# A change to a kernel

A Trainium2 kernel in raw Bass. Each change is traced through the code before it is run; then its result is given, and at the end why.

## The inputs

The reference program's inputs, by name, type and shape:

~~~text
x: float32 [4, 256, 128]
ctx_1024: float32 [4, 256, 128]
g_xattn: float32 [1]
g_ffn: float32 [1]
L0_ffn_router_w: float32 [8, 128]
L0_ffn_actor_w1: float32 [50, 128]
L0_ffn_actor_b1: float32 [50]
L0_ffn_actor_w2: float32 [6, 50]
L0_ffn_actor_b2: float32 [6]
L0_ffn_gate_w: float32 [8, 336, 128]
L0_ffn_up_w: float32 [8, 336, 128]
L0_ffn_down_w: float32 [8, 128, 336]
~~~

## The kernel

This version passes the check below. Parts that the changes do not touch are left out, as marked.

~~~python
from contextlib import ExitStack
import concourse.bass as bass
from concourse import mybir
BATCH, ROWS, DIM = 4, 256, 128
EXPERTS, INNER, MAX_K, ACTOR = 8, 336, 6, 50
P = 128
TILES = BATCH * ROWS // P
HALVES = ROWS // P
DIRS = 2
PROBLEMS = DIRS * BATCH
LANE_COLS = 32
LANES = ROWS // LANE_COLS
QUAD = 32
QUADS = P // QUAD
PAIR = PROBLEMS // QUADS
LAG = 2
GROUP = 8
RING = 4 * GROUP
SKEW = LAG * (LANES - 1)
STEPS = P + SKEW
GROUPS = -(-STEPS // GROUP)
FIRST_TURN = 7
BLOCK = 8
BLOCKS = P // BLOCK
CHUNK_ENDS = [64, 112, 128]
CHUNKS = len(CHUNK_ENDS)
SLOT = QUAD // PAIR
D_PROBLEM = ROWS * P
D_SIZE = PROBLEMS * D_PROBLEM
M_PAD = 16
M_ROW = 2 * (M_PAD + P + 16)
M_LANE = LANE_COLS * M_ROW - 2 * LAG
M_PROBLEM = LANES * M_LANE
M_SIZE = PROBLEMS * M_PROBLEM + 2 * M_ROW
SUB = 112
SUBS = INNER // SUB
HALF_TOKENS = BATCH * P
FAR = 1e30
LABEL = 1.0 / 1024
ACTOR_PAD = 64
TURN_BANK = [7, 3]
MAP_BANKS = 6
DOWN_LAG = 3
POOL_LOWS = 8
SCALE_FIRST = (0, HALVES * EXPERTS - 2)
UNITS = HALVES * EXPERTS
V_TOTAL = UNITS * SUBS
V_SCORES = 7
def v_wide(u):
    return max(SUBS * u + DOWN_LAG + 1, V_SCORES + 1 + u)
def v_scale(u):
    if u == UNITS - 2:
        return V_TOTAL - 1
    return max(SUBS * u + DOWN_LAG + 3, V_SCORES + 2 + u)
def v_part(h):
    return v_scale((h + 1) * EXPERTS - 2) + (2 if h == HALVES - 1 else 3)
def v_turn(h):
    return v_scale((h + 1) * EXPERTS - 1) + (0 if h == HALVES - 1 else 2)
def adds(u):
    return u - u // EXPERTS - (u + 1) // EXPERTS
C_IDENT, C_DIAG, C_BATCH, C_EARLIER, C_ORDER, C_FIRST, C_MINE, C_PICK, C_LANE = 0, 128, 144, 272, 336, 344, 345, 349, 357
C_TURN = C_LANE + 12 * LANES
C_WIDTH = C_TURN + P
H_IDENT, H_LABEL, H_TWICE, H_TWICE2, H_TWICE4 = 0, 128, 384, 640, 896
H_WIDTH = 1152
def build(nc, x_tok, ctx_t, ctx_blk, gates, w_gate, w_up, w_down, w_router, w_a1, b_a1, w_a2, b_a2,
          const32, const16, const_meet, dist_dram, mask_dram, out):
    F32, F16, F32R = mybir.dt.float32, mybir.dt.float16, mybir.dt.float32r
    ALU, ACT, AX = mybir.AluOpType, mybir.ActivationFunctionType, mybir.AxisListType
    with ExitStack() as stack:
        def sb(name, shape, dtype=F32):
            return stack.enter_context(nc.sbuf_tensor(name, shape, dtype))
        def sem(name):
            return stack.enter_context(nc.semaphore(name))
        x = sb("x", [P, TILES, DIM])
        c32 = sb("c32", [P, C_WIDTH])
        c16 = sb("c16", [P, H_WIDTH], F16)
# ... lines 78 to 92 left out
        with nc.sbuf_tensor("gu_w", [P, EXPERTS, 2, INNER], F32) as gu_w, \
                nc.sbuf_tensor("dn_w", [SUB, EXPERTS, SUBS * DIM], F32) as dn_w:
# ... lines 95 to 103 left out
        alignment = ExitStack()
        def sb(name, shape, dtype=F32):
            return alignment.enter_context(nc.sbuf_tensor(name, shape, dtype))
        KT = sb("KT", [P, HALVES, PROBLEMS, P, 2], F16)
        ctxb = sb("ctxb", [P, BLOCK, DIM])
        ctx_part = sb("ctx_part", [P, BLOCK, DIM], F32R)
        ctx_hi = sb("ctx_hi", [P, BLOCK, BATCH, DIM], F32R)
        ctx_lo = sb("ctx_lo", [P, BLOCK, BATCH, DIM], F32R)
        early = ExitStack()
        def sb(name, shape, dtype=F32):
            return early.enter_context(nc.sbuf_tensor(name, shape, dtype))
        ctxT = sb("ctxT", [P, BATCH * ROWS])
        ctxsq = sb("ctxsq", [P, BATCH * ROWS])
        xnT = sb("xnT", [P, DIRS, TILES * P])
        DT = sb("DT", [P, HALVES * DIRS, BATCH, P])
        Dk = sb("Dk", [P, LANE_COLS, STEPS])
        ring = sb("ring", [P, RING, LANE_COLS + 1])
        mring = sb("mring", [P, RING, LANE_COLS])
        minus = sb("minus", [P, P])
        K = sb("K", [P, LANE_COLS, STEPS + 2, 2], F16)
        cheapest = sb("cheapest", [PROBLEMS, 1])
        top_place = sb("top_place", [PROBLEMS, 1])
        early.close()
        def sb(name, shape, dtype=F32):
            return alignment.enter_context(nc.sbuf_tensor(name, shape, dtype))
        notleft = sb("notleft", [P, BLOCK, ROWS], F16)
        up = sb("up", [P, BLOCK, ROWS], F16)
        exit2 = sb("exit2", [P, BLOCK, ROWS], F16)
        upsum = sb("upsum", [P, BLOCK, ROWS], F16)
        lab = sb("lab", [P, 2, ROWS + 1], F16)
        lab_t = sb("lab_t", [P, ROWS], F16)
        lab_e = sb("lab_e", [P, ROWS], F16)
# ... lines 136 to 143 left out
        def sb(name, shape, dtype=F32):
            return stack.enter_context(nc.sbuf_tensor(name, shape, dtype))
# ... lines 146 to 170 left out
        bank = [stack.enter_context(nc.psum_tensor(f"bank{i}", [P, 512], F32)) for i in range(8)]
        x_in, ctx_in, c32_in, c16_in, ctxb_in = map(sem, ("x_in", "ctx_in", "c32_in", "c16_in", "ctxb_in"))
        gates_in, weights_in, router_in = map(sem, ("gates_in", "weights_in", "router_in"))
        cleared = sem("cleared")
        ring_clear = sem("ring_clear")
        dve_step = sem("dve_step")
# ... lines 177 to 182 left out
        dot_psum, sqdist_ready, dist_ready = map(sem, ("dot_psum", "sqdist_ready", "dist_ready"))
        dist_stored = [sem(f"dist_stored_{h}") for h in range(HALVES)]
        lane_in = [sem(f"lane_in_{lane}") for lane in range(LANES)]
        turned_ready = sem("turned_ready")
        bb_psum, table_in, ends_psum, met, traced_ready = map(sem, ("bb_psum", "table_in", "ends_psum", "met", "traced_ready"))
        masks_stored = sem("masks_stored")
        sweep = sem("sweep")
        diff_ready = sem("diff_ready")
        signs_ready = sem("signs_ready")
        masks_moved = sem("masks_moved")
        w_hi_ready, w_lo_ready = sem("w_hi_ready"), sem("w_lo_ready")
        masks_psum, notleft_ready, up_ready, exit_ready = map(sem, ("masks_psum", "notleft_ready", "up_ready", "exit_ready"))
        up_label_ready, upsum_ready = sem("up_label_ready"), sem("upsum_ready")
        labels_ready, map_psum, entries_ready = map(sem, ("labels_ready", "map_psum", "entries_ready"))
# ... lines 197 to 212 left out
        stack.enter_context(nc.allow_non_contiguous_dma(reason="single columns of small operands"))
        block = stack.enter_context(nc.Block())
        ident = c32[:, C_IDENT:C_IDENT + P]
        ident16 = c16[:, H_IDENT:H_IDENT + P]
        def half16(t, at):
            return t[:, at:at + ROWS]
        def map_at(i):
            return bank[i // 2 % MAP_BANKS][0:PROBLEMS, (i % 2) * ROWS:(i % 2 + 1) * ROWS]
        units = [(h, e) for h in range(HALVES) for e in range(EXPERTS)]
        def low_operands(v):
            slot = v % (2 * SUBS)
            return dict(out=act_lo[:, slot, :], in0=act[:, v % 2, :], in1=act_hi[:, slot, :].bitcast(F32), op=ALU.subtract)
        def low_made(v):
            return (pool_low_ready, v + 1) if v < POOL_LOWS else (act_lo_ready, v + 1 - POOL_LOWS)
        def dist_at(g, c, i):
            return g * D_PROBLEM + c * P + i
        def dist_store(part):
            h, direction = part // DIRS, part % DIRS
            dst = bass.AP(dist_dram.tensor, dist_at(direction * BATCH, h * P, 0), [[P, P], [D_PROBLEM, BATCH], [1, P]])
            return dst, DT[:, part, :, :]
        def lanes_load(lane):
            src = bass.AP(dist_dram.tensor, dist_at(0, lane * LANE_COLS, 0), [[D_PROBLEM, PROBLEMS], [P, LANE_COLS], [1, P]])
            return Dk[lane:P:SLOT, :, LAG * lane:LAG * lane + P], src
        def group_len(group):
            return min(GROUP, STEPS - group * GROUP)
        def chunk_steps(chunk):
            groups_to = [0] + [-(-(end + SKEW) // GROUP) for end in CHUNK_ENDS]
            sent, upto = [0 if not g else min(g * GROUP, STEPS) + 1 for g in groups_to[chunk:chunk + 2]]
            return sent, upto, groups_to[chunk + 1]
        def mask_at(g, c, row):
            return g * M_PROBLEM + c * M_ROW + 2 * (M_PAD + row)
        def mask_store(chunk, g):
            sent, upto, _ = chunk_steps(chunk)
            dst = bass.AP(mask_dram.tensor, mask_at(g, 0, sent - 1),
                          [[M_LANE, LANES], [M_ROW, LANE_COLS], [1, 2 * (upto - sent)]])
            return dst, K[g * SLOT:g * SLOT + LANES, :, sent:upto, :].rearrange("c j t m -> c j (t m)")
        def mask_load(chunk, h):
            begin, end = ([0] + CHUNK_ENDS)[chunk:chunk + 2]
            src = bass.AP(mask_dram.tensor, mask_at(0, h * P, begin),
                          [[M_ROW, P], [M_PROBLEM, PROBLEMS], [1, 2 * (end - begin)]])
            return KT[:, h, :, begin:end, :].rearrange("p g t m -> p g (t m)"), src
        meeting = slice(0, PROBLEMS)
        place, place_label = xnT[meeting, 0, 0:2 * ROWS], xnT[meeting, 0, 2 * ROWS:4 * ROWS]
        is_best, total = ctxsq[meeting, 0:2 * ROWS], ctxsq[meeting, 2 * ROWS:4 * ROWS]
        ranked, ends = xnT[meeting, 1, 0:2 * ROWS], xnT[meeting, 1, 2 * ROWS:3 * ROWS]
        def last_row(lane):
            return (P - 1 + LAG * lane) % RING
        @block.sync
        def _(sp):
            sp.dma_start(x[:], x_tok).then_inc(x_in, 16)
            sp.dma_start(c32[:], const32).then_inc(c32_in, 16)
            sp.dma_start(gin[:], gates).then_inc(gates_in, 16)
# ... lines 265 to 273 left out
            for lane in range(LANES):
                sp.wait_ge(lane_in[lane], 16)
            sp.dma_start(c16[:], const16).then_inc(c16_in, 16)
            sp.dma_start(ctxb[:], ctx_blk).then_inc(ctxb_in, 16)
            sp.dma_start(gu_w[:, :, 0, :], w_gate).then_inc(weights_in, 16)
            sp.dma_start(gu_w[:, :, 1, :], w_up).then_inc(weights_in, 16)
            sp.dma_start(dn_w[:], w_down).then_inc(weights_in, 16)
            for dst, src in ((wr[:], w_router), (wa1[:], w_a1), (ba1[:], b_a1), (wa2[0:ACTOR, :], w_a2),
                             (wa2[ACTOR:ACTOR + 1, :], b_a2)):
                sp.dma_start(dst, src).then_inc(router_in, 16)
            for chunk in range(CHUNKS):
                groups = chunk_steps(chunk)[2]
                sp.wait_ge(signs_ready, 2 * groups)
                for g in range(PROBLEMS):
                    sp.dma_start(*mask_store(chunk, g)).then_inc(masks_stored, 16)
                sp.wait_ge(masks_stored, 16 * PROBLEMS * (chunk + 1))
                for h in range(HALVES):
                    sp.dma_start(*mask_load(chunk, h)).then_inc(masks_moved, 16)
            for h in range(HALVES):
                sp.wait_ge(result_ready, h + 1)
                sp.dma_start(out[:, h], result[:, h * BATCH:(h + 1) * BATCH, :]).then_inc(out_done, 16)
            sp.wait_ge(out_done, 16 * HALVES)
        @block.gpsimd
        def _(pool):
            nc.gpsimd.memset(warm_in[:], 0.0).then_inc(warm_clear, 1)
            nc.gpsimd.memset(warm_w[:], 0.0).then_inc(warm_clear, 1)
            nc.gpsimd.memset(ones[:], 1.0).then_inc(cleared, 1)
            nc.gpsimd.memset(Dk[:], FAR).then_inc(cleared, 1)
            nc.gpsimd.memset(K[:, :, 0:2, :], 0.0).then_inc(cleared, 1)
            pool.wait_ge(ctx_hi_ready, 1)
            nc.gpsimd.tensor_tensor(out=ctxb[:], in0=ctxb[:], in1=ctx_part[:].bitcast(F32), op=ALU.subtract)\
                .then_inc(ctx_low, 1)
            for k in range(EXPERTS):
                pool.wait_ge(w_hi_ready, 2 * (k + 1))
                nc.gpsimd.tensor_tensor(out=gu_lo[:, k], in0=gu_w[:, k], in1=gu_hi[:, k].bitcast(F32), op=ALU.subtract)\
                    .then_inc(w_lo_ready, 1)
                nc.gpsimd.tensor_tensor(out=dn_lo[:, k], in0=dn_w[:, k], in1=dn_hi[:, k].bitcast(F32), op=ALU.subtract)\
                    .then_inc(w_lo_ready, 1)
            pool.wait_ge(up_label_ready, 1)
            pool.wait_ge(c16_in, 16)
            pool.wait_ge(labels_ready, 1)
            nc.gpsimd.tensor_tensor(out=upsum[:], in0=upsum[:],
                                    in1=half16(c16, H_TWICE2).unsqueeze(1).to_broadcast([P, BLOCK, ROWS]),
                                    op=ALU.add).then_inc(upsum_ready, 1)
            pool.wait_ge(upsum_ready, 1)
            pool.wait_ge(notleft_ready, BLOCK // 2)
            nc.gpsimd.tensor_tensor(out=exit2[:], in0=upsum[:], in1=notleft[:], op=ALU.mult).then_inc(exit_ready, 1)
            pool.wait_ge(x1_ready, HALVES)
            nc.gpsimd.memset(actor[32:ACTOR_PAD, :], 1.0).then_inc(actor_ones, 1)
            def add_expert(u):
                h, e = units[u]
                if 0 < e < EXPERTS - 1:
                    pool.wait_ge(pool_low_ready, min(v_scale(u) + 2, POOL_LOWS))
                    pool.wait_ge(scaled_ready, u + 1)
                    if e > 1:
                        pool.wait_ge(acc_ready, adds(u) - 1)
                    nc.gpsimd.tensor_tensor(out=acc[:, h], in0=acc[:, h], in1=scaled[:, u % 2], op=ALU.add)\
                        .then_inc(acc_ready, 1)
# ... lines 332 to 349 left out
        def _(sc):
# ... lines 351 to 360 left out
            for h in range(HALVES):
                sc.wait_ge(xnT_psum, BATCH * (h + 1))
                if h:
                    sc.wait_ge(turned_ready, 1)
                nc.scalar.activation(xnT[:, 0, h * 512:(h + 1) * 512], bank[h][:], ACT.Copy, scale=-2.0).then_inc(xnT_ready, 1)
            for part in range(HALVES * DIRS):
                sc.wait_ge(sqdist_ready, BATCH * (part + 1))
                nc.scalar.activation(DT[:, part], DT[:, part], ACT.Sqrt).then_inc(dist_ready, 1)
            def sign_group(group):
                n, t = group_len(group), group * GROUP
                sc.wait_ge(diff_ready, 2 * (group + 1))
                for plane in range(2):
                    nc.scalar.activation(K[:, :, t + 1 + plane:t + 1 + plane + n, plane], bank[group % 4][:, plane * ROWS:plane * ROWS + n * LANE_COLS].rearrange("p (t j) -> p j t", t=n),
                                         ACT.Sign).then_inc(signs_ready, 1)
            def expert_highs(k):
                sc.wait_ge(weights_in, 48)
                nc.scalar.activation(gu_hi[:, k], gu_w[:, k], ACT.Copy).then_inc(w_hi_ready, 1)
                nc.scalar.activation(dn_hi[:, k], dn_w[:, k], ACT.Copy).then_inc(w_hi_ready, 1)
            nc.scalar.activation(minus[:], ident, ACT.Copy, scale=-1.0).then_inc(minus_ready, 1)
            sc.wait_ge(cleared, 3)
            for group in range(FIRST_TURN):
                sign_group(group)
# ... lines 383 to 400 left out
            for b in range(BATCH):
                nc.scalar.activation(ctx_lo[:, :, b, :], ctxb[:], ACT.Copy,
                                     scale=c32[:, C_MINE + b:C_MINE + b + 1]).then_inc(ctx_lo_ready, 1)
            for pr in range(BLOCK // 2):
                sc.wait_ge(masks_psum, 2 * (pr + 1))
                src = bank[4 + pr][:].bitcast(F16)[:, 0:2 * ROWS].rearrange("p (r j) -> p r j", r=2)
                nc.scalar.activation(up[:, 2 * pr:2 * pr + 2, :], src, ACT.Relu).then_inc(up_ready, 1)
            sc.wait_ge(up_ready, BLOCK // 2)
            nc.scalar.activation(upsum[:], up[:], ACT.Copy, scale=LABEL).then_inc(up_label_ready, 1)
            for r in range(BLOCK - 1, -1, -1):
                sc.wait_ge(traced_ready, BLOCK - r)
                nc.scalar.activation(path[0:P // 2, r, :], traced[0:P // 2, r, :], ACT.Copy).then_inc(path_ready, 1)
                nc.scalar.activation(path[P // 2:P, r, :], traced[P // 2:P, r, ::-1], ACT.Copy).then_inc(path_ready, 1)
            def roots(h):
                tiles = slice(h * BATCH, (h + 1) * BATCH)
                sc.wait_ge(var2_ready, h + 1)
                nc.scalar.activation(std[:, tiles], var[:, tiles], ACT.Sqrt).then_inc(std2_ready, 1)
            def high_tokens(h):
                sc.wait_ge(xT_psum, h + 1)
                nc.scalar.activation(xT_hi[:, h * 512:(h + 1) * 512], bank[6 + h][:], ACT.Copy).then_inc(xT_hi_ready, 1)
            def whole_tokens(h):
                sc.wait_ge(xT_lo_ready, h + 1)
                nc.scalar.activation(xT[:, h * 512:(h + 1) * 512], bank[6 + h][:], ACT.Copy).then_inc(xT_ready, 1)
# ... lines 424 to 430 left out
            def silu_tile(v):
                sc.wait_ge(gu_psum, v + 1)
                if v >= 2:
                    sc.wait_ge(act_ready, v - 1)
                nc.scalar.activation(silu[:, v % 2, :], bank[v % 2][0:SUB, :], ACT.Silu).then_inc(silu_ready, 1)
            def high_part(v):
                sc.wait_ge(act_ready, v + 1)
                if v >= 2 * SUBS:
                    sc.wait_ge(down_psum, v - 2 * SUBS + 1)
                nc.scalar.activation(act_hi[:, v % (2 * SUBS), :], act[:, v % 2, :], ACT.Copy).then_inc(act_hi_ready, 1)
# ... lines 441 to 466 left out
        def _(dve):
            steps = [0]
            def link(ins):
                steps[0] += 1
                ins.then_inc(dve_step, 1)
                dve.wait_ge(dve_step, steps[0])
            def moments(src, tiles, var_sem):
                for n in tiles:
                    nc.vector.bn_stats(stats[:, n, :], src[:, n, :]).then_inc(dve_step, 1)
                steps[0] += len(tiles)
                dve.wait_ge(dve_step, steps[0])
                for n in tiles:
                    nc.vector.bn_aggr(mv[:, n, :], stats[:, n, :]).then_inc(dve_step, 1)
                steps[0] += len(tiles)
                dve.wait_ge(dve_step, steps[0])
                own = slice(tiles[0], tiles[-1] + 1)
                nc.vector.tensor_scalar(var[:, own], mv[:, own, 1], 1e-5, None, ALU.add).then_inc(var_sem, 1)
            def normed(src, tiles, out_sem):
                own = slice(tiles[0], tiles[-1] + 1)
                link(nc.vector.reciprocal(rstd[:, own], std[:, own]))
                if out_sem is xn_ready:
                    link(nc.vector.tensor_tensor(out=square[:], in0=rstd[:], in1=rstd[:], op=ALU.mult))
                    nc.vector.scalar_tensor_tensor(out=bb[:], in0=mv[:, :, 1], scalar=float(DIM), in1=square[:],
                                                   op0=ALU.mult, op1=ALU.mult).then_inc(bb_ready, 1)
                for n in tiles:
                    nc.vector.tensor_scalar(xn[:, n, :], src[:, n, :], mv[:, n, 0:1], rstd[:, n:n + 1],
                                            ALU.subtract, ALU.mult).then_inc(out_sem, 1)
# ... lines 494 to 552 left out
            nc.vector.scalar_tensor_tensor(out=ranked, in0=place, scalar=top_place[:, 0:1],
                                           in1=place_label, op0=ALU.is_equal, op1=ALU.mult,
                                           accum_out=entry[:, BLOCKS - 1:BLOCKS]).then_inc(met, 1)
            dve.wait_ge(met, 1)
            dve.wait_ge(w_lo_ready, 2 * EXPERTS)
            link(nc.vector.memset(lab[:, :, 0:1], 0.0))
            dve.wait_ge(c16_in, 16)
            link(nc.vector.tensor_copy(lab[:, 0, 1:ROWS + 1], half16(c16, H_LABEL)))
            def not_left(pr):
                dve.wait_ge(masks_psum, 2 * (pr + 1))
                src = bank[pr][:].bitcast(F16)[:, 0:2 * ROWS].rearrange("p (r j) -> p r j", r=2)
                nc.vector.tensor_scalar(notleft[:, 2 * pr:2 * pr + 2, :], src, 0.0, None, ALU.is_ge)\
                    .then_inc(notleft_ready, 1)
            not_left(0)
            for r in range(BLOCK):
                src, dst = lab[:, r % 2], lab[:, (r + 1) % 2]
                dve.wait_ge(up_ready, r // 2 + 1)
                nc.vector.tensor_tensor(out=lab_t[:], in0=src[:, 1:ROWS + 1], in1=up[:, r, :], op=ALU.min)\
                  .then_inc(dve_step, 1)
                if r % 2 and r < BLOCK - 1:
                    not_left(r // 2 + 1)
                steps[0] += 1
                dve.wait_ge(dve_step, steps[0])
                link(nc.vector.tensor_tensor(out=lab_e[:], in0=lab_t[:], in1=src[:, 0:ROWS], op=ALU.max))
                dve.wait_ge(notleft_ready, r // 2 + 1)
                scan = nc.vector.tensor_tensor_scan(out=dst[:, 1:ROWS + 1], data0=notleft[:, r, :], data1=lab_e[:],
                                                    initial=0.0, op0=ALU.max, op1=ALU.min)
                if r < BLOCK - 1:
                    link(scan)
                else:
                    scan.then_inc(labels_ready, 1)
            for k in range(BLOCKS - 1, 0, -1):
                i = BLOCKS - 1 - k
                dve.wait_ge(map_psum, min(i // 2 * 2 + 2, BLOCKS - 1))
                if k < BLOCKS - 1:
                    dve.wait_ge(entries_ready, BLOCKS - 1 - k)
# ... lines 589 to 597 left out
            def path_row(r):
                nc.vector.scalar_tensor_tensor(out=traced[:, r, :], in0=half16(c16, H_TWICE4), scalar=q[:, r:r + 1],
                                               in1=within[:, r, :], op0=ALU.is_gt, op1=ALU.mult).then_inc(traced_ready, 1)
# ... lines 601 to 611 left out
            def residual(h):
                tiles = slice(h * BATCH, (h + 1) * BATCH)
                dve.wait_ge(attn_psum, h + 1)
                nc.vector.scalar_tensor_tensor(out=x1[:, tiles, :], in0=bank[h][:].rearrange("p (b d) -> p b d", b=BATCH),
                                               scalar=tg[:, 0:1], in1=x[:, tiles, :], op0=ALU.mult, op1=ALU.add)\
                    .then_inc(x1_ready, 1)
            def low_tokens(h):
                dve.wait_ge(xT_hi_ready, h + 1)
                nc.vector.tensor_tensor(out=xT_lo[:, h * 512:(h + 1) * 512], in0=bank[6 + h][:],
                                        in1=xT_hi[:, h * 512:(h + 1) * 512].bitcast(F32), op=ALU.subtract)\
                    .then_inc(xT_lo_ready, 1)
# ... lines 623 to 635 left out
            def wide(a, n):
                return a.unsqueeze(2).to_broadcast([P, TILES, n])
            top, total_prob, inv, best, where, spare = tile1
            def largest():
                dve.wait_ge(router_psum, 1)
                link(nc.vector.tensor_copy(logit[:], bank[6][:, 0:64].rearrange("p (n e) -> p n e", n=TILES)))
                link(nc.vector.tensor_reduce(out=top[:], in_=logit[:], axis=AX.X, op=ALU.max))
                nc.vector.tensor_tensor(out=shifted[:], in0=logit[:], in1=wide(top[:], EXPERTS), op=ALU.subtract)\
                    .then_inc(shifted_ready, 1)
            def rank_equal():
                mine = logit[:].unsqueeze(3).to_broadcast([P, TILES, EXPERTS, EXPERTS])
                others = logit[:].unsqueeze(2).to_broadcast([P, TILES, EXPERTS, EXPERTS])
                earlier = c32[:, C_EARLIER:C_EARLIER + 64].rearrange("p (e o) -> p e o", e=EXPERTS)
                link(nc.vector.tensor_tensor(out=pair[:], in0=others, in1=mine, op=ALU.is_equal))
                link(nc.vector.tensor_tensor(out=pair[:], in0=pair[:],
                                             in1=earlier.unsqueeze(1).to_broadcast([P, TILES, EXPERTS, EXPERTS]),
                                             op=ALU.mult))
            def rank_larger():
                mine = logit[:].unsqueeze(3).to_broadcast([P, TILES, EXPERTS, EXPERTS])
                others = logit[:].unsqueeze(2).to_broadcast([P, TILES, EXPERTS, EXPERTS])
                link(nc.vector.tensor_tensor(out=pair2[:], in0=others, in1=mine, op=ALU.is_gt))
                link(nc.vector.tensor_tensor(out=pair[:], in0=pair[:], in1=pair2[:], op=ALU.add))
                link(nc.vector.tensor_reduce(out=rank[:], in_=pair[:], axis=AX.X, op=ALU.add))
            def counts():
                dve.wait_ge(choice_psum, 1)
                link(nc.vector.tensor_scalar(choice[:], bank[7][:, 0:64].rearrange("p (n e) -> p n e", n=TILES)[:, :, 0:MAX_K],
                                             -30.0, 30.0, ALU.max, ALU.min))
                link(nc.vector.tensor_reduce(out=best[:], in_=choice[:], axis=AX.X, op=ALU.max))
                link(nc.vector.tensor_tensor(out=first[:], in0=choice[:], in1=wide(best[:], MAX_K), op=ALU.is_equal))
                order = c32[:, C_ORDER:C_ORDER + MAX_K].unsqueeze(1).to_broadcast([P, TILES, MAX_K])
                link(nc.vector.tensor_tensor(out=first[:], in0=first[:], in1=order, op=ALU.mult))
                link(nc.vector.tensor_reduce(out=where[:], in_=first[:], axis=AX.X, op=ALU.max))
                link(nc.vector.tensor_tensor(out=rank[:], in0=rank[:], in1=wide(where[:], EXPERTS), op=ALU.add))
                link(nc.vector.tensor_scalar(rank[:], rank[:], MAX_K + 1.0, tg[:, 1:2], ALU.is_lt, ALU.mult))
            def scores():
                dve.wait_ge(exp_ready, 1)
                link(nc.vector.tensor_reduce(out=total_prob[:], in_=prob[:], axis=AX.X, op=ALU.add))
                link(nc.vector.reciprocal(inv[:], total_prob[:]))
                link(nc.vector.tensor_tensor(out=prob[:], in0=prob[:], in1=wide(inv[:], EXPERTS), op=ALU.mult))
                link(nc.vector.tensor_tensor(out=prob[:], in0=prob[:], in1=rank[:], op=ALU.mult))
                link(nc.vector.tensor_copy(score_r[:], prob[:]))
                link(nc.vector.tensor_copy(score2[:, :, 0:EXPERTS], score_r[:].bitcast(F32)))
                nc.vector.tensor_tensor(out=score2[:, :, EXPERTS:2 * EXPERTS], in0=prob[:], in1=score_r[:].bitcast(F32),
                                        op=ALU.subtract).then_inc(score_ready, 1)
            def product(v):
                dve.wait_ge(silu_ready, v + 1)
                if v >= 2:
                    dve.wait_ge(act_hi_ready, v - 1)
                    dve.wait_ge(*low_made(v - 2))
                nc.vector.tensor_tensor(out=act[:, v % 2, :], in0=silu[:, v % 2, :], in1=bank[2 + v % 2][0:SUB, :],
                                        op=ALU.mult).then_inc(act_ready, 1)
            def low_part(v):
                dve.wait_ge(act_ready, v + 1)
                dve.wait_ge(act_hi_ready, v + 1)
                dve.wait_ge(down_psum, v - 2 * SUBS + 1)
                nc.vector.tensor_tensor(**low_operands(v)).then_inc(act_lo_ready, 1)
# ... lines 692 to 702 left out
            def finish(h, last):
                tiles = slice(h * BATCH, (h + 1) * BATCH)
                if last:
                    dve.wait_ge(last_psum, h + 1)
                    dve.wait_ge(partial_ready, h + 1)
                else:
                    dve.wait_ge(acc_psum, h + 1)
                nc.vector.tensor_tensor(out=result[:, tiles, :], in0=bank[TURN_BANK[h] if last else 7][:].rearrange("p (b d) -> p b d", b=BATCH),
                                        in1=(result if last else x1)[:, tiles, :], op=ALU.add)\
                    .then_inc(result_ready if last else partial_ready, 1)
# ... lines 713 to 739 left out
        def _(pe):
            mm = nc.tensor.matmul
            def warm_up(count, at=0):
                for _ in range(count):
                    last = mm(bank[at][:], warm_w[:], warm_in[:], start=True, stop=True)
                last.then_inc(warm, 1)
# ... lines 746 to 769 left out
            def group_diffs(group):
                s, n = group * GROUP % RING, group_len(group)
                pe.wait_ge(sweep, 3 * (group * GROUP + n))
                if group >= 4:
                    pe.wait_ge(signs_ready, 2 * (group - 3))
                left = ring[:, s:s + n, 0:LANE_COLS]
                for plane, other in enumerate((mring[:, s:s + n, :], ring[:, s:s + n, 1:LANE_COLS + 1])):
                    dst = bank[group % 4][:, plane * ROWS:plane * ROWS + n * LANE_COLS]
                    mm(dst, ident, left, start=True, stop=False)
                    mm(dst, minus[:], other, start=False, stop=True).then_inc(diff_ready, 1)
# ... lines 780 to 785 left out
            for part in range(2):
                for lane in range(LANES):
# ... lines 788 to 790 left out
                    mm(bank[5][0:PROBLEMS, at:at + LANE_COLS], picked, row[:, LANE_COLS:0:-1] if part else row[:, 1:LANE_COLS + 1],
                       start=True, stop=True).then_inc(ends_psum, 1)
            pe.wait_ge(warm, 1)
            pe.wait_ge(signs_ready, 2 * GROUPS)
            warm_up(16)
            pe.wait_ge(met, 1)
            pe.wait_ge(c16_in, 16)
            pe.wait_ge(masks_moved, 16 * HALVES * CHUNKS)
            pe.wait_ge(sqdist_ready, DIRS * TILES)
            for r in range(BLOCK):
                for plane in range(2):
                    for h in range(HALVES):
                        at = (r % 2) * ROWS + h * P
                        src = KT[:, h].rearrange("p g (k r) m -> p (g k) r m", r=BLOCK)[:, :, r, plane]
                        last = nc.tensor.transpose(bank[plane * 4 + r // 2][:].bitcast(F16)[:, at:at + P], src, ident16)
                last.then_inc(masks_psum, 1)
            pe.wait_ge(labels_ready, 1)
            pe.wait_ge(up_ready, BLOCK // 2)
            for k in range(BLOCKS - 1, 0, -1):
                i = BLOCKS - 1 - k
                if i % 2 == 0 and i >= 2 * MAP_BANKS:
                    pe.wait_ge(entries_ready, i - 2 * MAP_BANKS + 2)
                mm(map_at(i), ident16[:, k::BLOCKS], lab[:, 0, 1:ROWS + 1], start=True, stop=True).then_inc(map_psum, 1)
            pe.wait_ge(entries_ready, BLOCKS - 9)
            warm_up(8, 7)
            pe.wait_ge(entries_ready, BLOCKS - 1)
            pe.wait_ge(gate_ready, 1)
            mm(bank[6][:, 0:BLOCKS], c32[0:PROBLEMS, C_BATCH:C_BATCH + P], entry[:], start=True, stop=True)\
                .then_inc(entry_psum, 1)
            warm_up(9, 7)
            pe.wait_ge(ctx_hi_ready, 1 + BATCH)
            pe.wait_ge(ctx_lo_ready, BATCH)
            pe.wait_ge(up_ready, BLOCK // 2)
            pe.wait_ge(notleft_ready, BLOCK // 2)
            for i, r in enumerate(range(BLOCK - 1, -1, -1)):
                pe.wait_ge(path_ready, 2 * (i + 1))
                for h in range(HALVES):
# ... lines 828 to 830 left out
                    if i == BLOCK - 1:
                        last.then_inc(attn_psum, 1)
            warm_up(14, 7)
            def turn_tokens(h):
                for b in range(BATCH):
                    pe.wait_ge(xn2_ready, h * BATCH + b + 1)
                    last = nc.tensor.transpose(bank[6 + h][:, b * P:(b + 1) * P], xn[:, h * BATCH + b, :], ident)
                last.then_inc(xT_psum, 1)
            turn_tokens(0)
            warm_up(8, 7)
            def split_mm(dst, w_hi, w_lo, a_hi, a_lo, start, stop):
                mm(dst, w_hi, a_hi, start=start, stop=False)
                mm(dst, w_hi, a_lo, start=False, stop=False)
                return mm(dst, w_lo, a_hi, start=False, stop=stop)
# ... lines 845 to 858 left out
            def down(v):
                u, m = v // SUBS, v % SUBS
                h, e = units[u]
                pe.wait_ge(act_hi_ready, v + 1)
                pe.wait_ge(*low_made(v))
                if m == 0 and u >= 2:
                    pe.wait_ge(scaled_ready, u - 1)
                slot, col = v % (2 * SUBS), slice(m * DIM, (m + 1) * DIM)
                split_mm(bank[4 + u % 2][:], dn_hi[:, e, col], dn_lo[:, e, col], act_hi[:, slot, :], act_lo[:, slot, :],
                         m == 0, m == SUBS - 1).then_inc(down_psum, 1)
            def router_actor():
                pe.wait_ge(router_in, 80)
                for h in range(HALVES):
                    pe.wait_ge(xT_ready, h + 1)
                    mm(bank[4 + h][0:ACTOR, :], wa1[:], xT[:, h * 512:(h + 1) * 512], start=True, stop=True)\
                        .then_inc(actor_psum, 1)
                    for n in range(h * BATCH, (h + 1) * BATCH):
                        last = mm(bank[6][:, n * EXPERTS:(n + 1) * EXPERTS], xT[:, n * P:(n + 1) * P], wr[:],
                                  start=True, stop=True)
                last.then_inc(router_psum, 1)
            def choices():
                pe.wait_ge(actor_ready, HALVES)
                for n in range(TILES):
                    dst = bank[7][:, n * EXPERTS:n * EXPERTS + MAX_K]
                    last = mm(dst, actor[0:ACTOR + 1, n * P:(n + 1) * P], wa2[:], start=True, stop=True)
                last.then_inc(choice_psum, 1)
            pe.wait_ge(w_lo_ready, 2 * EXPERTS)
            for v in range(v_turn(HALVES - 1) + 1):
# ... lines 887 to 915 left out
                for h in range(HALVES):
# ... lines 917 to 923 left out
                    if v == v_turn(h):
# ... lines 925 to 930 left out
                        for b in range(BATCH):
                            last = nc.tensor.transpose(bank[TURN_BANK[h]][:, b * P:(b + 1) * P], scaled[:, u % 2, b * P:(b + 1) * P], ident)
                        last.then_inc(last_psum, 1)
def constants():
    import numpy as np
    c32 = np.zeros((P, C_WIDTH), np.float32)
    p = np.arange(P)
    c32[p, C_IDENT + p] = 1
    c32[p, C_DIAG + p % BLOCKS] = 1
    c32[p // BLOCKS, C_BATCH + p] = 1
    e = np.arange(EXPERTS)
    c32[:, C_EARLIER:C_EARLIER + 64] = (e[None, :] < e[:, None]).reshape(-1)
    c32[p, C_TURN + P - 1 - p] = 1
    for lane in range(LANES):
        for x in range(12):
            g = x % PROBLEMS
            c32[g * SLOT + lane, C_LANE + 12 * lane + x] = 1
    c32[:, C_ORDER:C_ORDER + MAX_K] = MAX_K - np.arange(MAX_K)
    c32[p, C_MINE + p // BLOCKS % BATCH] = 1
    c32[p, C_PICK + p % EXPERTS] = 1
    c32[:, C_FIRST] = np.where(p % SLOT == 0, 0.0, FAR)
    c16 = np.zeros((P, H_WIDTH), np.float16)
    c16[p, H_IDENT + p] = 1
    j = np.arange(ROWS)
    for at, v in ((H_LABEL, 2 * j + 1), (H_TWICE, 2 * j), (H_TWICE2, 2 * j + 2), (H_TWICE4, 2 * j + 4)):
        c16[:, at:at + ROWS] = v * LABEL
    meet = np.zeros((PROBLEMS, 2, 2, ROWS), np.float32)
    for g in range(PROBLEMS):
# ... lines 959 to 964 left out
def kernel(x, ctx_1024, g_xattn, g_ffn, L0_ffn_router_w, L0_ffn_actor_w1, L0_ffn_actor_b1, L0_ffn_actor_w2,
# ... lines 966 to 970 left out
    c32, c16, meet = constants()
    ctx = a(ctx_1024).reshape(BATCH, DIRS, P, DIM)
    ctx = np.stack([ctx[:, 0], ctx[:, 1, ::-1]], axis=1)
    arrays = {
        "x_tok": a(x).reshape(BATCH, HALVES, P, DIM).transpose(2, 1, 0, 3).reshape(P, TILES, DIM),
        "ctx_t": ctx.transpose(1, 0, 2, 3).reshape(PROBLEMS * P, DIM).T,
        "ctx_blk": ctx.transpose(1, 0, 2, 3).reshape(PROBLEMS * BLOCKS, BLOCK, DIM),
        "gates": np.concatenate([a(g_xattn), a(g_ffn)]).reshape(1, 2),
        "w_gate": a(L0_ffn_gate_w).transpose(2, 0, 1),
        "w_up": a(L0_ffn_up_w).transpose(2, 0, 1),
# ... lines 981 to 992 left out
    aps = [nc.dram_tensor(k, v.shape, mybir.dt.from_np(v.dtype), kind="ExternalInput").ap() for k, v in arrays.items()]
    out = nc.dram_tensor("out", (P, HALVES, BATCH, DIM), mybir.dt.float32, kind="ExternalOutput").ap()
    dist_dram = nc.dram_tensor("dist_dram", (D_SIZE,), mybir.dt.float32, kind="Internal").ap()
    mask_dram = nc.dram_tensor("mask_dram", (M_SIZE,), mybir.dt.float16, kind="Internal").ap()
# ... lines 997 to 1001 left out
~~~

## The check

Each version is built for the chip and then run in the instruction-level simulator with its race detector on. The run must end, and the outputs must be finite and agree with the reference within bounds. A version can fail by a data race, a semaphore race, a deadlock, NaN or inf, wrong values, a read of memory that it has not written, or a refusal by the build. The simulator fills memory that was never written with NaN and refuses most reads of bytes that still belong to an earlier tile.

## Change 1, to the kernel above

~~~diff
--- before.py
+++ after.py
@@ -22,21 +22,21 @@
 FIRST_TURN = 7
 BLOCK = 8
 BLOCKS = P // BLOCK
-CHUNK_ENDS = [64, 112, 128]
+CHUNK_ENDS = [48, 96, 120, 128]
 CHUNKS = len(CHUNK_ENDS)
 SLOT = QUAD // PAIR
 D_PROBLEM = ROWS * P
 D_SIZE = PROBLEMS * D_PROBLEM
-M_PAD = 16
-M_ROW = 2 * (M_PAD + P + 16)
-M_LANE = LANE_COLS * M_ROW - 2 * LAG
-M_PROBLEM = LANES * M_LANE
-M_SIZE = PROBLEMS * M_PROBLEM + 2 * M_ROW
+M_ROW = 2 * ROWS
+M_PROBLEM = P * M_ROW
+M_SIZE = PROBLEMS * M_PROBLEM
+HALF_PARTS = P // DIRS
 SUB = 112
 SUBS = INNER // SUB
 HALF_TOKENS = BATCH * P
 FAR = 1e30
 LABEL = 1.0 / 1024
+TIE = 1e-30
 ACTOR_PAD = 64
 TURN_BANK = [7, 3]
 MAP_BANKS = 6
@@ -60,9 +60,10 @@
     return u - u // EXPERTS - (u + 1) // EXPERTS
 C_IDENT, C_DIAG, C_BATCH, C_EARLIER, C_ORDER, C_FIRST, C_MINE, C_PICK, C_LANE = 0, 128, 144, 272, 336, 344, 345, 349, 357
 C_TURN = C_LANE + 12 * LANES
-C_WIDTH = C_TURN + P
-H_IDENT, H_LABEL, H_TWICE, H_TWICE2, H_TWICE4 = 0, 128, 384, 640, 896
-H_WIDTH = 1152
+C_TIE = C_TURN + P
+C_WIDTH = C_TIE + 2
+H_BLOCK, H_LABEL, H_TWICE, H_TWICE2, H_TWICE4, H_EXIT = 0, 128, 384, 640, 896, 1152
+H_WIDTH = 1408
 def build(nc, x_tok, ctx_t, ctx_blk, gates, w_gate, w_up, w_down, w_router, w_a1, b_a1, w_a2, b_a2,
           const32, const16, const_meet, dist_dram, mask_dram, out):
     F32, F16, F32R = mybir.dt.float32, mybir.dt.float16, mybir.dt.float32r
@@ -104,7 +105,7 @@
         alignment = ExitStack()
         def sb(name, shape, dtype=F32):
             return alignment.enter_context(nc.sbuf_tensor(name, shape, dtype))
-        KT = sb("KT", [P, HALVES, PROBLEMS, P, 2], F16)
+        masks = sb("masks", [P, BLOCK, ROWS, 2], F16)
         ctxb = sb("ctxb", [P, BLOCK, DIM])
         ctx_part = sb("ctx_part", [P, BLOCK, DIM], F32R)
         ctx_hi = sb("ctx_hi", [P, BLOCK, BATCH, DIM], F32R)
@@ -120,14 +121,12 @@
         ring = sb("ring", [P, RING, LANE_COLS + 1])
         mring = sb("mring", [P, RING, LANE_COLS])
         minus = sb("minus", [P, P])
-        K = sb("K", [P, LANE_COLS, STEPS + 2, 2], F16)
+        K = sb("K", [P, STEPS + 2, LANE_COLS, 2], F16)
         cheapest = sb("cheapest", [PROBLEMS, 1])
         top_place = sb("top_place", [PROBLEMS, 1])
         early.close()
         def sb(name, shape, dtype=F32):
             return alignment.enter_context(nc.sbuf_tensor(name, shape, dtype))
-        notleft = sb("notleft", [P, BLOCK, ROWS], F16)
-        up = sb("up", [P, BLOCK, ROWS], F16)
         exit2 = sb("exit2", [P, BLOCK, ROWS], F16)
         upsum = sb("upsum", [P, BLOCK, ROWS], F16)
         lab = sb("lab", [P, 2, ROWS + 1], F16)
@@ -185,7 +184,7 @@
         lane_in = [sem(f"lane_in_{lane}") for lane in range(LANES)]
         turned_ready = sem("turned_ready")
         bb_psum, table_in, ends_psum, met, traced_ready = map(sem, ("bb_psum", "table_in", "ends_psum", "met", "traced_ready"))
-        masks_stored = sem("masks_stored")
+        masks_stored = [sem(f"masks_stored_{chunk}") for chunk in range(CHUNKS)]
         sweep = sem("sweep")
         diff_ready = sem("diff_ready")
         signs_ready = sem("signs_ready")
@@ -213,7 +212,6 @@
         stack.enter_context(nc.allow_non_contiguous_dma(reason="single columns of small operands"))
         block = stack.enter_context(nc.Block())
         ident = c32[:, C_IDENT:C_IDENT + P]
-        ident16 = c16[:, H_IDENT:H_IDENT + P]
         def half16(t, at):
             return t[:, at:at + ROWS]
         def map_at(i):
@@ -235,22 +233,21 @@
             return Dk[lane:P:SLOT, :, LAG * lane:LAG * lane + P], src
         def group_len(group):
             return min(GROUP, STEPS - group * GROUP)
-        def chunk_steps(chunk):
-            groups_to = [0] + [-(-(end + SKEW) // GROUP) for end in CHUNK_ENDS]
-            sent, upto = [0 if not g else min(g * GROUP, STEPS) + 1 for g in groups_to[chunk:chunk + 2]]
-            return sent, upto, groups_to[chunk + 1]
-        def mask_at(g, c, row):
-            return g * M_PROBLEM + c * M_ROW + 2 * (M_PAD + row)
-        def mask_store(chunk, g):
-            sent, upto, _ = chunk_steps(chunk)
-            dst = bass.AP(mask_dram.tensor, mask_at(g, 0, sent - 1),
-                          [[M_LANE, LANES], [M_ROW, LANE_COLS], [1, 2 * (upto - sent)]])
-            return dst, K[g * SLOT:g * SLOT + LANES, :, sent:upto, :].rearrange("c j t m -> c j (t m)")
-        def mask_load(chunk, h):
-            begin, end = ([0] + CHUNK_ENDS)[chunk:chunk + 2]
-            src = bass.AP(mask_dram.tensor, mask_at(0, h * P, begin),
-                          [[M_ROW, P], [M_PROBLEM, PROBLEMS], [1, 2 * (end - begin)]])
-            return KT[:, h, :, begin:end, :].rearrange("p g t m -> p g (t m)"), src
+        def chunk_rows(chunk):
+            return ([0] + CHUNK_ENDS)[chunk], CHUNK_ENDS[chunk]
+        def groups_for(chunk, lane):
+            return -(-(CHUNK_ENDS[chunk] + LAG * lane) // GROUP)
+        def mask_store(chunk, lane):
+            begin, end = chunk_rows(chunk)
+            dst = bass.AP(mask_dram.tensor, begin * M_ROW + 2 * LANE_COLS * lane,
+                          [[M_PROBLEM, PROBLEMS], [M_ROW, end - begin], [1, 2 * LANE_COLS]])
+            own = slice(begin + LAG * lane + 1, end + LAG * lane + 1)
+            return dst, K[lane:P:SLOT, own, :, :].rearrange("g t j m -> g t (j m)")
+        def mask_load(block, direction):
+            at = direction * HALF_PARTS + block * BATCH
+            src = bass.AP(mask_dram.tensor, direction * BATCH * M_PROBLEM + block * BLOCK * M_ROW,
+                          [[M_PROBLEM, BATCH], [1, BLOCK * M_ROW]])
+            return masks[at:at + BATCH].rearrange("p r j m -> p (r j m)"), src
         meeting = slice(0, PROBLEMS)
         place, place_label = xnT[meeting, 0, 0:2 * ROWS], xnT[meeting, 0, 2 * ROWS:4 * ROWS]
         is_best, total = ctxsq[meeting, 0:2 * ROWS], ctxsq[meeting, 2 * ROWS:4 * ROWS]
@@ -281,14 +278,18 @@
             for dst, src in ((wr[:], w_router), (wa1[:], w_a1), (ba1[:], b_a1), (wa2[0:ACTOR, :], w_a2),
                              (wa2[ACTOR:ACTOR + 1, :], b_a2)):
                 sp.dma_start(dst, src).then_inc(router_in, 16)
-            for chunk in range(CHUNKS):
-                groups = chunk_steps(chunk)[2]
-                sp.wait_ge(signs_ready, 2 * groups)
-                for g in range(PROBLEMS):
-                    sp.dma_start(*mask_store(chunk, g)).then_inc(masks_stored, 16)
-                sp.wait_ge(masks_stored, 16 * PROBLEMS * (chunk + 1))
-                for h in range(HALVES):
-                    sp.dma_start(*mask_load(chunk, h)).then_inc(masks_moved, 16)
+            for group in range(1, GROUPS + 2):
+                for chunk in range(CHUNKS):
+                    for lane in range(LANES):
+                        if groups_for(chunk, lane) == group:
+                            sp.wait_ge(signs_ready, 2 * group)
+                            sp.dma_start(*mask_store(chunk, lane)).then_inc(masks_stored[chunk], 16)
+                    if groups_for(chunk, LANES - 1) + (chunk < CHUNKS - 1) == group:
+                        begin, end = chunk_rows(chunk)
+                        sp.wait_ge(masks_stored[chunk], 16 * LANES)
+                        for block in range(begin // BLOCK, end // BLOCK):
+                            for direction in range(DIRS):
+                                sp.dma_start(*mask_load(block, direction)).then_inc(masks_moved, 16)
             for h in range(HALVES):
                 sp.wait_ge(result_ready, h + 1)
                 sp.dma_start(out[:, h], result[:, h * BATCH:(h + 1) * BATCH, :]).then_inc(out_done, 16)
@@ -299,7 +300,8 @@
             nc.gpsimd.memset(warm_w[:], 0.0).then_inc(warm_clear, 1)
             nc.gpsimd.memset(ones[:], 1.0).then_inc(cleared, 1)
             nc.gpsimd.memset(Dk[:], FAR).then_inc(cleared, 1)
-            nc.gpsimd.memset(K[:, :, 0:2, :], 0.0).then_inc(cleared, 1)
+            nc.gpsimd.memset(K[:, 0:2, :, :], 0.0).then_inc(cleared, 1)
+            pool.wait_ge(sweep, 3 * STEPS)
             pool.wait_ge(ctx_hi_ready, 1)
             nc.gpsimd.tensor_tensor(out=ctxb[:], in0=ctxb[:], in1=ctx_part[:].bitcast(F32), op=ALU.subtract)\
                 .then_inc(ctx_low, 1)
@@ -313,11 +315,11 @@
             pool.wait_ge(c16_in, 16)
             pool.wait_ge(labels_ready, 1)
             nc.gpsimd.tensor_tensor(out=upsum[:], in0=upsum[:],
-                                    in1=half16(c16, H_TWICE2).unsqueeze(1).to_broadcast([P, BLOCK, ROWS]),
+                                    in1=half16(c16, H_EXIT).unsqueeze(1).to_broadcast([P, BLOCK, ROWS]),
                                     op=ALU.add).then_inc(upsum_ready, 1)
             pool.wait_ge(upsum_ready, 1)
-            pool.wait_ge(notleft_ready, BLOCK // 2)
-            nc.gpsimd.tensor_tensor(out=exit2[:], in0=upsum[:], in1=notleft[:], op=ALU.mult).then_inc(exit_ready, 1)
+            pool.wait_ge(masks_moved, 16 * DIRS * BLOCKS)
+            nc.gpsimd.tensor_tensor(out=exit2[:], in0=upsum[:], in1=masks[:, :, :, 0], op=ALU.mult).then_inc(exit_ready, 1)
             pool.wait_ge(x1_ready, HALVES)
             nc.gpsimd.memset(actor[32:ACTOR_PAD, :], 1.0).then_inc(actor_ones, 1)
             def add_expert(u):
@@ -370,8 +372,9 @@
                 n, t = group_len(group), group * GROUP
                 sc.wait_ge(diff_ready, 2 * (group + 1))
                 for plane in range(2):
-                    nc.scalar.activation(K[:, :, t + 1 + plane:t + 1 + plane + n, plane], bank[group % 4][:, plane * ROWS:plane * ROWS + n * LANE_COLS].rearrange("p (t j) -> p j t", t=n),
-                                         ACT.Sign).then_inc(signs_ready, 1)
+                    nc.scalar.activation(K[:, t + 1 + plane:t + 1 + plane + n, :, plane],
+                                         bank[group % 4][:, plane * ROWS:plane * ROWS + n * LANE_COLS].rearrange("p (t j) -> p t j", t=n),
+                                         ACT.Sign, bias=c32[:, C_TIE + plane:C_TIE + plane + 1]).then_inc(signs_ready, 1)
             def expert_highs(k):
                 sc.wait_ge(weights_in, 48)
                 nc.scalar.activation(gu_hi[:, k], gu_w[:, k], ACT.Copy).then_inc(w_hi_ready, 1)
@@ -401,12 +404,8 @@
             for b in range(BATCH):
                 nc.scalar.activation(ctx_lo[:, :, b, :], ctxb[:], ACT.Copy,
                                      scale=c32[:, C_MINE + b:C_MINE + b + 1]).then_inc(ctx_lo_ready, 1)
-            for pr in range(BLOCK // 2):
-                sc.wait_ge(masks_psum, 2 * (pr + 1))
-                src = bank[4 + pr][:].bitcast(F16)[:, 0:2 * ROWS].rearrange("p (r j) -> p r j", r=2)
-                nc.scalar.activation(up[:, 2 * pr:2 * pr + 2, :], src, ACT.Relu).then_inc(up_ready, 1)
-            sc.wait_ge(up_ready, BLOCK // 2)
-            nc.scalar.activation(upsum[:], up[:], ACT.Copy, scale=LABEL).then_inc(up_label_ready, 1)
+            sc.wait_ge(masks_moved, 16 * DIRS * BLOCKS)
+            nc.scalar.activation(upsum[:], masks[:, :, :, 1], ACT.Copy, scale=0.5 * LABEL).then_inc(up_label_ready, 1)
             for r in range(BLOCK - 1, -1, -1):
                 sc.wait_ge(traced_ready, BLOCK - r)
                 nc.scalar.activation(path[0:P // 2, r, :], traced[0:P // 2, r, :], ACT.Copy).then_inc(path_ready, 1)
@@ -554,28 +553,15 @@
                                            in1=place_label, op0=ALU.is_equal, op1=ALU.mult,
                                            accum_out=entry[:, BLOCKS - 1:BLOCKS]).then_inc(met, 1)
             dve.wait_ge(met, 1)
-            dve.wait_ge(w_lo_ready, 2 * EXPERTS)
             link(nc.vector.memset(lab[:, :, 0:1], 0.0))
             dve.wait_ge(c16_in, 16)
             link(nc.vector.tensor_copy(lab[:, 0, 1:ROWS + 1], half16(c16, H_LABEL)))
-            def not_left(pr):
-                dve.wait_ge(masks_psum, 2 * (pr + 1))
-                src = bank[pr][:].bitcast(F16)[:, 0:2 * ROWS].rearrange("p (r j) -> p r j", r=2)
-                nc.vector.tensor_scalar(notleft[:, 2 * pr:2 * pr + 2, :], src, 0.0, None, ALU.is_ge)\
-                    .then_inc(notleft_ready, 1)
-            not_left(0)
+            dve.wait_ge(masks_moved, 16 * DIRS * BLOCKS)
             for r in range(BLOCK):
                 src, dst = lab[:, r % 2], lab[:, (r + 1) % 2]
-                dve.wait_ge(up_ready, r // 2 + 1)
-                nc.vector.tensor_tensor(out=lab_t[:], in0=src[:, 1:ROWS + 1], in1=up[:, r, :], op=ALU.min)\
-                  .then_inc(dve_step, 1)
-                if r % 2 and r < BLOCK - 1:
-                    not_left(r // 2 + 1)
-                steps[0] += 1
-                dve.wait_ge(dve_step, steps[0])
+                link(nc.vector.tensor_tensor(out=lab_t[:], in0=src[:, 1:ROWS + 1], in1=masks[:, r, :, 1], op=ALU.min))
                 link(nc.vector.tensor_tensor(out=lab_e[:], in0=lab_t[:], in1=src[:, 0:ROWS], op=ALU.max))
-                dve.wait_ge(notleft_ready, r // 2 + 1)
-                scan = nc.vector.tensor_tensor_scan(out=dst[:, 1:ROWS + 1], data0=notleft[:, r, :], data1=lab_e[:],
+                scan = nc.vector.tensor_tensor_scan(out=dst[:, 1:ROWS + 1], data0=masks[:, r, :, 0], data1=lab_e[:],
                                                     initial=0.0, op0=ALU.max, op1=ALU.min)
                 if r < BLOCK - 1:
                     link(scan)
@@ -792,25 +778,15 @@
                        start=True, stop=True).then_inc(ends_psum, 1)
             pe.wait_ge(warm, 1)
             pe.wait_ge(signs_ready, 2 * GROUPS)
-            warm_up(16)
+            warm_up(4)
             pe.wait_ge(met, 1)
             pe.wait_ge(c16_in, 16)
-            pe.wait_ge(masks_moved, 16 * HALVES * CHUNKS)
-            pe.wait_ge(sqdist_ready, DIRS * TILES)
-            for r in range(BLOCK):
-                for plane in range(2):
-                    for h in range(HALVES):
-                        at = (r % 2) * ROWS + h * P
-                        src = KT[:, h].rearrange("p g (k r) m -> p (g k) r m", r=BLOCK)[:, :, r, plane]
-                        last = nc.tensor.transpose(bank[plane * 4 + r // 2][:].bitcast(F16)[:, at:at + P], src, ident16)
-                last.then_inc(masks_psum, 1)
             pe.wait_ge(labels_ready, 1)
-            pe.wait_ge(up_ready, BLOCK // 2)
             for k in range(BLOCKS - 1, 0, -1):
                 i = BLOCKS - 1 - k
                 if i % 2 == 0 and i >= 2 * MAP_BANKS:
                     pe.wait_ge(entries_ready, i - 2 * MAP_BANKS + 2)
-                mm(map_at(i), ident16[:, k::BLOCKS], lab[:, 0, 1:ROWS + 1], start=True, stop=True).then_inc(map_psum, 1)
+                mm(map_at(i), c16[:, H_BLOCK + k * PROBLEMS:H_BLOCK + (k + 1) * PROBLEMS], lab[:, 0, 1:ROWS + 1], start=True, stop=True).then_inc(map_psum, 1)
             pe.wait_ge(entries_ready, BLOCKS - 9)
             warm_up(8, 7)
             pe.wait_ge(entries_ready, BLOCKS - 1)
@@ -820,8 +796,6 @@
             warm_up(9, 7)
             pe.wait_ge(ctx_hi_ready, 1 + BATCH)
             pe.wait_ge(ctx_lo_ready, BATCH)
-            pe.wait_ge(up_ready, BLOCK // 2)
-            pe.wait_ge(notleft_ready, BLOCK // 2)
             for i, r in enumerate(range(BLOCK - 1, -1, -1)):
                 pe.wait_ge(path_ready, 2 * (i + 1))
                 for h in range(HALVES):
@@ -936,8 +910,10 @@
     c32 = np.zeros((P, C_WIDTH), np.float32)
     p = np.arange(P)
     c32[p, C_IDENT + p] = 1
-    c32[p, C_DIAG + p % BLOCKS] = 1
-    c32[p // BLOCKS, C_BATCH + p] = 1
+    problem, block = p // HALF_PARTS * BATCH + p % BATCH, p % HALF_PARTS // BATCH
+    c32[p, C_DIAG + block] = 1
+    c32[problem, C_BATCH + p] = 1
+    c32[:, C_TIE], c32[:, C_TIE + 1] = TIE, -TIE
     e = np.arange(EXPERTS)
     c32[:, C_EARLIER:C_EARLIER + 64] = (e[None, :] < e[:, None]).reshape(-1)
     c32[p, C_TURN + P - 1 - p] = 1
@@ -946,13 +922,14 @@
             g = x % PROBLEMS
             c32[g * SLOT + lane, C_LANE + 12 * lane + x] = 1
     c32[:, C_ORDER:C_ORDER + MAX_K] = MAX_K - np.arange(MAX_K)
-    c32[p, C_MINE + p // BLOCKS % BATCH] = 1
+    c32[p, C_MINE + p % BATCH] = 1
     c32[p, C_PICK + p % EXPERTS] = 1
     c32[:, C_FIRST] = np.where(p % SLOT == 0, 0.0, FAR)
     c16 = np.zeros((P, H_WIDTH), np.float16)
-    c16[p, H_IDENT + p] = 1
+    c16[p, H_BLOCK + block * PROBLEMS + problem] = 1
     j = np.arange(ROWS)
-    for at, v in ((H_LABEL, 2 * j + 1), (H_TWICE, 2 * j), (H_TWICE2, 2 * j + 2), (H_TWICE4, 2 * j + 4)):
+    for at, v in ((H_LABEL, 2 * j + 1), (H_TWICE, 2 * j), (H_TWICE2, 2 * j + 2), (H_TWICE4, 2 * j + 4),
+                  (H_EXIT, 2 * j + 2.5)):
         c16[:, at:at + ROWS] = v * LABEL
     meet = np.zeros((PROBLEMS, 2, 2, ROWS), np.float32)
     for g in range(PROBLEMS):
@@ -974,7 +951,7 @@
     arrays = {
         "x_tok": a(x).reshape(BATCH, HALVES, P, DIM).transpose(2, 1, 0, 3).reshape(P, TILES, DIM),
         "ctx_t": ctx.transpose(1, 0, 2, 3).reshape(PROBLEMS * P, DIM).T,
-        "ctx_blk": ctx.transpose(1, 0, 2, 3).reshape(PROBLEMS * BLOCKS, BLOCK, DIM),
+        "ctx_blk": ctx.reshape(BATCH, DIRS, BLOCKS, BLOCK, DIM).transpose(1, 2, 0, 3, 4).reshape(P, BLOCK, DIM),
         "gates": np.concatenate([a(g_xattn), a(g_ffn)]).reshape(1, 2),
         "w_gate": a(L0_ffn_gate_w).transpose(2, 0, 1),
         "w_up": a(L0_ffn_up_w).transpose(2, 0, 1),
~~~

### Trace

1. The hunks, in order.
 - Constants: `CHUNK_ENDS`, `M_ROW`, `M_PROBLEM`, `TIE`, `C_TIE`, `H_BLOCK` and `H_EXIT` change or appear.
 - SBUF: `KT` becomes `masks`; `K` becomes time-major; `notleft` and `up` disappear, so the tensors opened after `early.close()` move.
 - Semaphores: one `masks_stored` per chunk.
 - SP: stores per lane, loads per block and direction.
 - Pool: new wait on `sweep`; uses `H_EXIT`; reads `masks` plane 0.
 - ScalarE: Sign takes a bias; the Relu evacuation goes; `upsum` comes from `masks` plane 1.
 - DVE: `not_left` and the `w_lo_ready` wait go.
 - PE: transposes and their waits go; the map operand is `H_BLOCK`.
 - Host: partition order becomes direction, block, batch.

2. Do the stores send the right rows? Step s writes K index s+1 on plane 0 and s+2 on plane 1. Row i of a lane is step i+2*lane, so `own = slice(begin + LAG * lane + 1, ...)` is right. Chunk 0, lane 0 takes K 1..48, all written after ceil(48/8)=6 groups. Chunk 1, lane 3 ends at 96+6=102, group 13, signs through K 104. Chunk 3, lane 7 ends at 142, group 18 = GROUPS. `sp.wait_ge(signs_ready, 2 * group)` covers both planes. K index 1, plane 1 comes from the Pool memset, behind `cleared`. Every stored byte has a writer.

3. Do the loads match? Loads occur at groups 9, 15, 18 and 18, inside range(1, 20). Each waits for 16*8=128 on its own chunk's semaphore, so partial increments of different chunks cannot mix. The source is [M_PROBLEM,4],[1,4096] with M_ROW=512; the destination is four partitions of 8*256*2=4096 elements. `masks_moved` ends at 16*2*16=512, and every consumer waits for 512. `masks` is 8192 bytes per partition, exactly what `KT` took. Settled.

4. Are the new mask values equivalent? Bias +1e-30 makes a tie +1 on plane 0; -1e-30 makes it -1 on plane 1. `c32` holds these columns and already feeds `minus` through `ident` on ScalarE before any sign group. Labels lie between 0 and 511/1024. In the scan, max(-1, state) keeps the state and max(1, state) lets the min take `lab_e`, as 0/1 did. `min(src, -1)` followed by a max with a nonnegative label acts as 0 did. `upsum` is ±0.5 plus 2j+2.5, giving 2j+2 or 2j+3 label units as before; 512.5/1024 is exact in fp16.

5. One exception exists: row 0 of lane 0 has plane 1 equal to 0, giving 2j+2.5. Only the first row of a problem is affected, and the printed test `H_TWICE4 > q` compares even numbers, so 2.5 and 2 decide alike there. `exit2` can now be negative where it was 0; its consumers are in omitted lines, so nothing is claimed from them.

6. Is the partition order consistent? p = direction*64 + block*4 + batch. `C_DIAG`, `C_BATCH`, `C_MINE`, `ctx_blk` and the load's `at` all use it. The map operand for k is c16 columns 8k..8k+7, selecting one partition per problem. Directions still split at partition 64, as the `path` halves need. This agrees throughout.

7. PE and PSUM: the removed transposes took away waits on `masks_moved`, `sqdist_ready` and `up_ready`. Maps write banks 0 to 5 only after `labels_ready`, raised by DVE after its meeting work; sign reads of banks 0 to 3 end by `signs_ready, 2 * GROUPS`. `warm_up(4)` follows that wait. No printed PSUM use is left unordered.

8. Pool: `pool.wait_ge(sweep, 3 * STEPS)` is 426, the count the last `group_diffs` also waits for. Its following work needs only ScalarE's printed signals, and the printed `ctx_lo` loop comes after the sign groups. No cycle shows.

9. Where do the tensors after `early.close()` land? Early begins with `ctxT` at 0..4095, `ctxsq` at 4096..8191 and `xnT` at 8192..16383, relative to its base. Before the change the reuse was `notleft` 0, `up` 4096, `exit2` 8192, `upsum` 12288. Now `exit2` is 0..4095, `upsum` is 8*256*2=4096 bytes at 4096..8191, and `lab` starts at 8192. So `upsum` lies exactly on `ctxsq`, and `lab` on `xnT`.

10. Is `lab` safe over `place`? The memset of `lab` is on DVE after `dve.wait_ge(met, 1)`, and the last printed reader of `place` and `place_label` raises `met`. That closes it, and losing the `w_lo_ready` wait does not reopen it. `exit2` over `ctxT` is written by Pool after `labels_ready`, later than the meeting.

11. Is `upsum` safe over `ctxsq`? `is_best, total = ctxsq[meeting, 0:2 * ROWS], ctxsq[meeting, 2 * ROWS:4 * ROWS]` puts the meeting's scratch on partitions 0..7 of those bytes. The meeting ends with DVE's `met`. The new writer is ScalarE: `sc.wait_ge(masks_moved, 16 * DIRS * BLOCKS)` then `activation(upsum[:], masks[:, :, :, 1], ...)`, on all 128 partitions.

12. Does `masks_moved` imply `met`? It follows SP's loads, then stores, then `signs_ready`, then ScalarE's signs, then `diff_ready` from PE, then `sweep` from DVE. That chain ends at the last sweep step. The meeting comes after the sweep, since the ends matmuls read the `ring` rows the sweep leaves and raise `ends_psum`. Does `ctx_low` help? It follows Pool's wait on `sweep` and `ctx_hi_ready`, neither shown to follow `met`.

13. What ordered it before? PE did `pe.wait_ge(met, 1)`, then the transposes raised `masks_psum`, ScalarE waited on `masks_psum`, made `up`, then wrote `upsum`. The change removes that whole path. PE still waits on `met`, but no printed ScalarE wait before `upsum` follows from PE after that point. The Trainium skill's architecture page states that engines are independent and order only through semaphores, so the DMA round trip being slower orders nothing.

14. Could an omitted ScalarE line wait on `met`? Lines 383 to 400 are left out, as are the DVE instructions that use `total` and `is_best`. The old code had no need for such a wait. On the printed lines the pair is unordered.

15. Weighing: data movement, values, partition maps and PSUM hold. The open fault is ScalarE's `upsum` write against DVE's meeting accesses to `ctxsq`, left without a semaphore path once the transposes went. The race detector is expected to report it; negative `exit2` values are a much smaller worry. Forecast: a data race.

Verdict before the run: it fails with a data race (chance of passing: 33 in 100).

### Result

The version failed with a data race.

~~~text
RaceCondition: Single-core race (core 0)
WRITE(upsum) without proper synchronization with prior op READ(ctxsq) which is DVE instruction #479, but this WRITE is only synchronized with DVE instructions through #473.
Prior Instruction I-1627 : DVE TensorScalarPtr wait:S[dve_step]>=23 out=[dt.float32@ctxsq_set:[[1024, 8], [1, 512]]] in=[dt.float32@ctxsq_set+512:[[1024, 8], [1, 512]], dt.float32@cheapest_set:[[1, 8], [1, 1]]] op0=AluOpType.is_equal reverse0=False op1=AluOpType.bypass reverse1=False apply_transpose=False is_tensor_scalar_addr=False is_scalar_tensor_tensor=False is_tensor_tensor_scan=False negate_second_output=False  update:S[dve_step]++1
Current Instruction I-442 : ACT Activation wait:S[masks_moved]>=512 out=[dt.float16@upsum_set:[[2048, 128], [1, 2048]]] in=[dt.float16@masks_set+1:[[4096, 128], [2, 2048]], 0, 0.00048828125, 0] func=ActivationFunctionType.Copy  update:S[up_label_ready]++1
~~~

## Trying a fix

Steps 11 to 13 found it: ACT I-442 writes `upsum` after `masks_moved` only, while DVE I-1627, #479, accesses `ctxsq`; ordering reaches #473. A repair can order ScalarE after `met`, and waiting directly before that write keeps the new DMA path.

~~~diff
--- before.py
+++ after.py
@@ -406,4 +406,5 @@
                                      scale=c32[:, C_MINE + b:C_MINE + b + 1]).then_inc(ctx_lo_ready, 1)
             sc.wait_ge(masks_moved, 16 * DIRS * BLOCKS)
+            sc.wait_ge(met, 1)
             nc.scalar.activation(upsum[:], masks[:, :, :, 1], ACT.Copy, scale=0.5 * LABEL).then_inc(up_label_ready, 1)
             for r in range(BLOCK - 1, -1, -1):
~~~

The increment of `met` comes with the last meeting instruction, behind DVE's accesses to `ctxsq`, so the new wait covers #479. The old ScalarE path also followed `met` through PE, and no printed meeting step needs `upsum`, so a deadlock is unlikely. No tensor moves. The remaining risk is a second race or wrong value in the left-out readers of `exit2`, hidden until now; it weighs less than the clear cure. Chance of passing: 82 in 100.

The patched version passed the check.

The run confirms that `sc.wait_ge(met, 1)` removes the reported race and that no other finding was hidden behind it in this check; the patched version was not run on a chip. The patch cures the fault. It gives up only an overlap of the `upsum` write with the meeting, which the shared bytes forbid. The lines just before the instruction that raises `met` are left out, #479's among them, so that #479 lies before it rests on the run and not on printed code.

## Why change 1 failed

The rule comes from the code and the message: `upsum` reuses SBUF bytes after `early.close()`, so its first write must be ordered behind the old tensor's last access.

In the passing kernel the ScalarE-written `up` lay on those bytes, and `upsum` on `xnT`. PE's wait on `met` came before the transposes that ScalarE waited for.

The architecture page calls unsynchronised access to the same memory a real hazard, so a run on a chip may go wrong: an early write would corrupt `total`.

The trace in hindsight. The trace's forecast was right. Steps 11 to 13 decided it and hold. Recounted: loads fall at groups 9, 15, 18 and 18; each chunk waits for 128; `masks_moved` ends at 512; `sweep` reaches 426; `masks` and `KT` both take 8192 bytes.

Step 8 says more than is printed: the line that raises `ctx_hi_ready` is left out, and Pool's later work also waits on `c16_in`, `labels_ready` and `masks_moved`, which ScalarE does not raise. The sign groups after the first seven are not on printed lines either, so its order of the `ctx_lo` loop after all of them is assumed. No deadlock came of it. Step 14 rested on left-out lines; the message settles it, since no hidden ScalarE wait ordered the pair. Step 5 left the consumers of `exit2` open, and its row-0 argument leaned on partly unseen path code. The patched version keeps those negative `exit2` values and passed, so they do not break this check.

To carry over. When a change deletes, adds or resizes tensors in a reused SBUF region, recompute where the tensors there land. For each, find a semaphore path from the old tensor's last access to the new first write, above all where the same change deletes a stage, on whatever engine, that carried that order.
